# A change to a kernel

A Trainium2 kernel in raw Bass. Each change is traced through the code before it is run; then its result is given, and at the end why.

## The inputs

The reference program's inputs, by name, type and shape:

~~~text
x: float32 [6250, 128]
src: int32 [100000]
dst: int32 [100000]
L0_gnn_W: float32 [128, 128]
L0_gnn_att_src: float32 [8, 16]
L0_gnn_att_dst: float32 [8, 16]
L0_gnn_bias: float32 [128]
L0_gnn_bn_gamma: float32 [128]
L0_gnn_bn_beta: float32 [128]
L1_gnn_W: float32 [128, 128]
L1_gnn_b: float32 [128]
L1_gnn_gamma: float32 [128]
L1_gnn_beta: float32 [128]
L2_gnn_W_pre: float32 [256, 128]
L2_gnn_b_pre: float32 [128]
L2_gnn_W_post: float32 [1664, 128]
L2_gnn_b_post: float32 [128]
L2_gnn_W_lin: float32 [128, 128]
L2_gnn_b_lin: float32 [128]
L2_gnn_gamma: float32 [128]
L2_gnn_beta: float32 [128]
L3_gnn_W_l: float32 [128, 128]
L3_gnn_b_l: float32 [128]
L3_gnn_W_r: float32 [128, 128]
L3_gnn_b_r: float32 [128]
L3_gnn_att: float32 [128]
L3_gnn_bias: float32 [128]
~~~

## The kernel

This version passes the check below. Parts that the changes do not touch are left out, as marked.

~~~python
import concourse.bass as bass
from concourse import mybir
from contextlib import ExitStack
import math
F32, I32, BF16 = mybir.dt.float32, mybir.dt.int32, mybir.dt.bfloat16
ALU, ACT, AX = mybir.AluOpType, mybir.ActivationFunctionType, mybir.AxisListType
P = 128
D = 128
N = 6250
E = 100000
TILES = -(-N // P)
LAST = N - (TILES - 1) * P
# ... lines 13 to 15 left out
GROUP = 8
GROUPS = -(-(CHUNKS + TILES - 1) // GROUP)
STEPS = GROUPS * GROUP
IT = -(-(STEPS + GROUP) // P)
SPAD = IT * P
SLOTS = GROUP * P
BIG = 1e38
HEADS, HF = 8, 16
# ... lines 24 to 27 left out
SRC_ROWS = 125
SRC_COLS = E // SRC_ROWS
# ... lines 30 to 35 stand in the diff
CH = 4
NCH = -(-TILES // CH)
PNA_PARTS = 13
def whole_program_tensors(nc, ctx):
    g = {"retired": None}
    def sb(name, shape, dt):
# ... lines 42 to 47 stand in the diff
    sb("iota_col", [P, 1], F32)
    sb("ones", [P, P], F32)
    sb("mhalf", [P, P], F32)
# ... lines 51 to 57 stand in the diff
    sb("cnt", [P, TILES], F32)
    sb("X", [P, TILES, D], F32)
    sb("end_idx", [P, TILES], I32)
# ... lines 61 to 71 left out
    sb("att", [D, 1], F32)
# ... lines 73 to 90 left out
def wait(eng, sem, value):
    if isinstance(value, int) and value <= 0:
        return
    eng.wait_ge(sem, value)
def wait_alone(eng, sem, value, stood):
    if isinstance(value, int) and value <= 0:
        return
    eng.wait_ge(sem, value)
    if not isinstance(value, int):
        eng.sem_inc(stood, 1)
# ... lines 101 to 106 left out
def in_groups_of_four(eng, body):
    rounds = GROUPS // 4
    for b in range(4):
        body(b, 0, b)
    with eng.Fori(1, rounds - 1) as i:
        for b in range(4):
            body(4 * i + b, i, b)
    for b in range(4):
        body(4 * (rounds - 1) + b, rounds - 1, b)
# ... lines 116 to 119 left out
def load_tiles(nc, engine, row, lo, n, top=TILES - 1):
    _, vals = nc.values_load_multi_w_load_instructions(
        row[0:1, bass.ds(lo, n)], engines=[engine], min_val=0, max_val=top,
        skip_runtime_bounds_check_because="the row is clamped to the last tile when it is built")
    return vals
def load_slots(nc, engine, g, lo):
    _, vals = nc.values_load_multi_w_load_instructions(
# ... lines 127 to 132 stand in the diff
    return vals
class Semaphores:
# ... lines 135 to 137 left out
    def __call__(self, name):
        self.all.append(self.held.enter_context(self.nc.semaphore(self.prefix + name)))
# ... lines 140 to 148 left out
def build_steps(nc, g, x, src, dst, w, H0, XPA, lo_f, hi_f):
    with ExitStack() as ctx:
        def sb(name, shape, dt):
            return ctx.enter_context(nc.sbuf_tensor(name, shape, dt))
        sem = Semaphores(nc, g, "")
# ... lines 154 to 168 left out
        before = sb("before", [P, IT, SPAD], BF16)
# ... lines 170 to 186 left out
        b_first = sb("b_first", [P, IT, P], BF16)
        carried = sb("carried", [P, IT], F32)
# ... lines 189 to 195 stand in the diff
        row_stats = sb("row_stats", [P, TILES, 6], F32)
        row_mv = sb("row_mv", [P, TILES, 2], F32)
# ... lines 198 to 200 left out
        ps_c = ctx.enter_context(nc.psum_tensor("ps_c", [P, 2, 512], F32))
# ... lines 202 to 204 left out
        HALF = SPAD // 2
# ... lines 206 to 235 left out
        copied = sem("copied")
# ... lines 237 to 241 left out
        gathered = g["gathered"][0]
# ... lines 243 to 269 left out
        with nc.Block() as block:
            @block.gpsimd
            def _(pool):
# ... lines 273 to 285 left out
                pool.affine_select(out=g["eye"][:], in_=g["eye"][:], compare_op=ALU.not_equal, fill=1.0,
                                   base=0, pattern=[[-1, P]], channel_multiplier=1).then_inc(consts, 1)
                pool.wait_ge(copied, 16 * 3)
                pool.wait_ge(v_done, 7)
                for k in range(IT):
                    pool.indirect_dma_start(
                        out=edges[:, k, :], out_offset=None, in_=g["step_rows"][:, :],
                        in_offset=bass.IndirectOffsetOnAxis(ap=chunk_i[:, k:k + 1], axis=0)).then_inc(gathered, 16)
# ... lines 294 to 300 left out
            def _(sp):
# ... lines 302 to 339 left out
                table = g["tab0"].rearrange("(t p) d -> p t d", p=P)
# ... lines 341 to 344 left out
                        for row, tile in (("row_loc", b_loc), ("row_start", b_start), ("row_end", b_end), ("row_first", b_first)):
# ... lines 346 to 383 left out
            def _(dve):
# ... lines 385 to 393 left out
                def tell_apart():
                    dve.wait_ge(raw_in, 16)
                    V.tensor_single_scalar(part, raw[:], P - 1, op=ALU.bitwise_and).then_inc(split, 1)
# ... lines 397 to 434 left out
                for h in range(2):
                    cols = slice(h * HALF, (h + 1) * HALF)
# ... lines 437 to 442 stand in the diff
                last_chunks = ps_c[64:65, :, 0:HALF].rearrange("o h (k s) -> o h k s", s=GROUP)[:, :, :, GROUP - 1]
                for r in range(4):
                    for h, width in enumerate((HALF // GROUP, GROUPS - HALF // GROUP)):
                        lo = h * (HALF // GROUP)
# ... lines 447 to 460 left out
                dve.wait_ge(gathered, 16 * IT)
# ... lines 462 to 498 left out
                step(V.tensor_scalar(b_end[:], v2[:], -BIG, None, ALU.mult))
# ... lines 500 to 505 stand in the diff
                dve.wait_ge(by_chunk_in, 16 * 3)
                V.tensor_copy(by_chunk_f[:], by_chunk[:]).then_inc(readied, 1)
                then(V.tensor_tensor(key[:], locp[:], v2[:], ALU.mult))
                for k in range(IT):
# ... lines 510 to 515 left out
                    ins = V.tensor_copy(g["chunk_src"][:, wide], ps_t[:, k % 2, 3 * P:3 * P + wide.stop - wide.start])
# ... lines 517 to 568 left out
class ResidualNorm:
    def __init__(self, nc, g, ctx, name, norm, ch, products, rows_ring, residual=True):
# ... lines 571 to 573 left out
        def sb(n, shape, dt=F32):
            return ctx.enter_context(nc.sbuf_tensor(name + n, shape, dt))
        self.sem = sem = Semaphores(nc, g, name)
# ... lines 577 to 630 left out
        V = self.nc.vector
# ... lines 632 to 648 left out
    def back(self, pe, j, rows=None):
# ... lines 650 to 665 left out
        V = self.nc.vector
# ... lines 667 to 713 left out
        self.eng, self.sem, self.n = eng, sem, before
# ... lines 715 to 717 left out
        self.eng.wait_ge(self.sem, self.n)
# ... lines 719 to 724 stand in the diff
def gat_pass(nc, g, table, destination, ACC, lo_f, hi_f):
    heads, hd, AC = HEADS, HF, ACC.shape[2]
    WC = D + heads
    ROWS = GROUP * heads
    CHANGES = GROUP + 2
    with ExitStack() as ctx:
        def sb(n, shape, dt=F32):
            return ctx.enter_context(nc.sbuf_tensor("e_" + n, shape, dt))
        def ps(n, shape):
            return ctx.enter_context(nc.psum_tensor("e_" + n, shape, F32))
        sem = Semaphores(nc, g, "e_")
        G = sb("G", [P, 4, GROUP, WC])
        LR = sb("LR", [P, 2, SLOTS], BF16)
# ... lines 738 to 776 left out
        before, beyond = ET[0:ROWS, 192:193], ET[0:ROWS, 200:201]
# ... lines 778 to 784 left out
        gathered = g["gathered"]
        base = g["rows_gathered"][:]
        locrow_in = [sem(f"locrow_in{c}") for c in range(2)]
        masks_in = [sem(f"masks_in{c}") for c in range(2)]
# ... lines 789 to 791 left out
        stood = sem("stood")
        split_done = sem("split_done")
# ... lines 794 to 820 left out
        rh_done = sem("rh_done")
# ... lines 822 to 829 left out
        with nc.Block() as block:
# ... lines 831 to 840 left out
                def body(k, i, b):
                    c = b % 2
                    wait(sp, st_done, k - 1)
                    sp.dma_start(LR[:, c, :], g["row_loc"][bass.ds(k * SLOTS, SLOTS)].partition_broadcast(P)).then_inc(locrow_in[c], 16)
                    if is_first(k):
                        for j, row in enumerate(("row_first", "row_end")):
                            sp.dma_start(edge[:, j, :], g[row][0:STEPS * P].rearrange("(s e) -> e s", e=P)[P - 1:P, :],
                                         allow_slow_non_contiguous=True).then_inc(edges_in, 16)
                    wait(sp, drop_done, k - 1)
                    for t, row in ((MS, "row_start"), (ME, "row_end"), (MF, "row_first")):
                        steps = g[row][bass.ds(k * SLOTS, SLOTS)].rearrange("(s e) -> s e", e=P)
                        sp.dma_start(t[:, c, :], steps.partition_broadcast(heads)).then_inc(masks_in[c], 16)
# ... lines 853 to 892 left out
                def body(k, i, b):
                    if not (isinstance(k, int) and k >= GROUPS - 2):
                        node_slots(k + 2, i + (b + 2) // 4, (b + 2) % 4)
                    squares(k, b, range(0, GROUP // 2))
                    factor(k)
                    squares(k, b, range(GROUP // 2, GROUP))
                    weights(k, b)
                    if not is_last(k):
                        whole_steps(k + 1, b + 1)
                    onehots(k, b)
# ... lines 903 to 1012 left out
                def body(k, i, b):
                    maxima_in_steps(k, i, b)
                    if not is_first(k):
                        weighted_rows(k - 1, (b + 3) % 4, (0, 1))
                        tiles = tiles_of(k - 1)
                    over_steps(k, b)
                    if not is_first(k):
                        weighted_rows(k - 1, (b + 3) % 4, (2, 3))
                    maxima(k, b)
                    if not is_first(k):
                        rescale(k - 1, tiles)
                        add(k - 1, tiles, range(0, 3))
                    differences(k, b)
                    if not is_first(k):
                        add(k - 1, tiles, range(3, 6))
                    factors_of_nodes(k)
                    if not is_last(k):
                        edge_scores(k + 1, i + (b + 1) // 4, (b + 1) % 4)
                    if not is_first(k):
                        add(k - 1, tiles, range(6, GROUP))
                    if not no_count(k):
                        sources_apart(k)
# ... lines 1035 to 1043 left out
            def _(pe):
# ... lines 1045 to 1073 left out
                def sums(k, b, steps):
                    if steps[0] == 0:
                        pe.wait_ge(s_done, k + 1)
                    for s in steps:
                        if s % 3 == 0:
                            wait(pe, acc_done, CHANGES * (k - 1) + 3 + min(s + 3, GROUP) if not is_first(k) else 1)
                        if s % 2 == 0:
                            pe.wait_ge(rh_done, 4 * k + s // 2 + 1)
# ... lines 1082 to 1088 left out
                def count(k):
# ... lines 1090 to 1095 left out
                pe.wait_ge(split_done, 5)
# ... lines 1097 to 1100 left out
                def body(k, i, b):
                    if not (isinstance(k, int) and k >= GROUPS - 2):
                        tiles = tiles_of(k + 2)
                    ends_of_steps(k)
                    if not is_first(k):
                        sums(k - 1, b + 1, range(0, 2))
                    states_to_steps(k)
                    if not is_first(k):
                        sums(k - 1, b + 1, range(2, 4))
                    turn_maxima(k)
                    if not is_first(k):
                        sums(k - 1, b + 1, range(4, GROUP))
                    spread_factors(k)
                    if not is_first(k) and not no_count(k - 1):
                        count(k - 1)
                    if not is_last(k):
                        turn_scores(k + 1, b + 1)
                    if not (isinstance(k, int) and k >= GROUPS - 2):
                        destinations(k + 2, b, tiles)
                in_groups_of_four(pe, body)
                sums(GROUPS - 1, GROUPS - 1, range(GROUP))
# ... lines 1122 to 1128 stand in the diff
        def sb(n, shape, dt=F32):
            return ctx.enter_context(nc.sbuf_tensor("v_" + n, shape, dt))
        sem = Semaphores(nc, g, "v_")
        G = sb("G", [P, 4, GROUP, AC + 1])
        XR = sb("XR", [P, TILES, 3, D], BF16)
        LR = sb("LR", [P, 2, SLOTS], BF16)
        ST = sb("ST", [P, 2, SLOTS], BF16)
        SQ = sb("SQ", [P, SLOTS], BF16)
# ... lines 1137 to 1158 left out
        GT = ctx.enter_context(nc.psum_tensor("v_GT", [P, SLOTS], F32))
        NX = ctx.enter_context(nc.psum_tensor("v_NX", [P, HALF * P], F32))
        NODES = ctx.enter_context(nc.psum_tensor("v_NODES", [P, 512], F32))
        ROWS = ctx.enter_context(nc.psum_tensor("v_ROWS", [P, 512], F32))
        nodes = NODES[:, 0:P]
        weights, factors = NX[:, 0:GROUP], NX[:, GROUP:2 * GROUP]
        scores, columns = ROWS[0:GROUP, 0:P], ROWS[:, P:P + GROUP]
        last_row, before = ROWS[0:1, 160:160 + GROUP], ROWS[0:GROUP, 192:193]
        gathered = g["gathered"]
        base = g["rows_gathered"][:]
        locrow_in = [sem(f"locrow_in{c}") for c in range(2)]
        masks_in = [sem(f"masks_in{c}") for c in range(2)]
        whole_in = sem("whole_in")
# ... lines 1172 to 1177 stand in the diff
        nx_done = sem("nx_done")
        nxs_done = sem("nxs_done")
# ... lines 1180 to 1198 left out
        rh_done = sem("rh_done")
# ... lines 1200 to 1204 left out
        def half(h):
            return slice(h * HALF * P, (h + 1) * HALF * P)
        with nc.Block() as block:
# ... lines 1208 to 1231 stand in the diff
                    tiles = slice(j * per, (j + 1) * per)
                    nc.scalar.copy(XR[:, tiles, 0, :], minus_xr[:, tiles, :]).then_inc(split_step, 1)
                    act.wait_ge(acc_done, j + 1)
                    nc.scalar.copy(XR[:, tiles, 1, :], minus_xr[:, tiles, :]).then_inc(split_step, 1)
                def node_slots(k, i, b):
                    c = b % 2
                    wait_alone(act, locrow_in[c], 16 * (2 * i + b // 2 + 1), stood)
                    if not isinstance(k, int) or k > 0:
                        wait_alone(act, st_done, k, stood)
                    nc.scalar.activation(SQ[:], LR[:, c, :], ACT.Square, bias=g["iota_col"][:], scale=-1.0).then_inc(sq_done, 1)
# ... lines 1242 to 1253 left out
                def weighted_rows(k, b):
# ... lines 1255 to 1258 left out
                    for s in range(GROUP):
                        wait_alone(act, mm_done, GROUP * (k - 1) + s + 1, stood)
                        nc.scalar.activation(RH[:, s, :], G[:, b, s, 0:AC], ACT.Copy, scale=PW[:, s:s + 1]).then_inc(rh_done, 1)
# ... lines 1262 to 1266 left out
                def body(k, i, b):
                    if not is_last(k):
                        destinations(k + 1, 1)
                    if not (isinstance(k, int) and k >= GROUPS - 2):
                        node_slots(k + 2, i + (b + 2) // 4, (b + 2) % 4)
                    exponentials(k)
                    weighted_rows(k, b)
                    if not (isinstance(k, int) and k >= GROUPS - 2):
                        destinations(k + 2, 0)
                in_groups_of_four(act, body)
            @block.vector
            def _(dve):
                V = nc.vector
                V.memset(state[:, 0:1], -BIG).then_inc(start, 1)
                V.tensor_copy(nodes, g["iota_row"][:]).then_inc(start, 1)
                V.tensor_scalar(att_of[:], att, 1.0 - SLOPE, None, ALU.mult).then_inc(start, 1)
                for j in range(PARTS):
                    tiles = slice(j * per, (j + 1) * per)
                    dve.wait_ge(split_step, 2 * j + 1)
# ... lines 1286 to 1292 stand in the diff
                    ins = V.tensor_scalar(others[:, h * SPAD // 2:(h + 1) * SPAD // 2], OUT[:, h, 0:SPAD // 2], g["iota_col"][:], None,
# ... lines 1294 to 1300 stand in the diff
                    wait(dve, columns_done, k)
                    V.tensor_tensor(LZ[:, half(h)], GT[:, half(h)], NXS[:, half(h)], ALU.max).then_inc(lz_done, 1)
                def maxima_in_steps(k, i, b):
                    c = b % 2
                    dve.wait_ge(masks_in[c], 48 * (2 * i + b // 2 + 1))
# ... lines 1306 to 1311 left out
                def onehots(k, b):
                    wait(dve, mm_done, GROUP * (k - 1))
                    V.tensor_tensor(S[:, b % 2], *onehot_rows(nodes, g["loc"], k), ALU.is_equal).then_inc(s_done, 1)
# ... lines 1315 to 1332 left out
                def columns_out(k, b):
                    dve.wait_ge(columns_done, k + 1)
                    V.tensor_tensor(cols[:], columns, G[:, b, :, D + 1], ALU.add).then_inc(cols_in, 1)
                def factors_of_nodes(k, b):
                    dve.wait_ge(pw_done, k + 1)
                    V.tensor_tensor(R[:, b % 2, :], PW[:, GROUP:2 * GROUP], others[:, bass.ds(k * GROUP, GROUP)], ALU.max).then_inc(r_done, 1)
# ... lines 1339 to 1353 left out
                def body(k, i, b):
                    if not is_first(k):
                        tiles = tiles_of(k - 1)
                    maxima_in_steps(k, i, b)
                    if not is_last(k):
                        larger(k + 1, 0)
                    over_steps(k, i, b)
                    onehots(k, b)
                    maxima(k, b)
                    if not is_first(k):
                        add(k - 1, b + 1, tiles, range(0, 3))
                    if not is_last(k):
                        larger(k + 1, 1)
                    if not is_first(k):
                        add(k - 1, b + 1, tiles, range(3, 6))
                    factors_of_nodes(k, b)
                    if not is_first(k):
                        add(k - 1, b + 1, tiles, range(6, GROUP))
                    if not is_last(k):
                        columns_out(k + 1, (b + 1) % 4)
# ... lines 1374 to 1377 left out
            def _(pe):
                def tiles_of(k):
                    return load_tiles(nc, mybir.EngineType.PE, g["tile_row"], k * GROUP, GROUP)
                def destinations(k, b, tiles, h):
# ... lines 1382 to 1385 left out
                    for s in range(HALF):
                        step = h * HALF + s
                        for part in range(3):
                            ins = nc.tensor.matmul(NX[:, s * P:(s + 1) * P],
                                                   XR[:, bass.ds(tiles[step], 1), part, :].rearrange("p o d -> p (o d)"),
                                                   ST[:, b % 2, step * P:(step + 1) * P], start=(part == 0), stop=(part == 2))
                    ins.then_inc(nx_done, 1)
                def turn(k, i, b, h):
                    if h == 0:
                        pe.wait_ge(gathered[b], base[b] + 16 * GROUP * (i + 1))
                    wait(pe, lz_done, 2 * (k - 1) + h + 1)
                    for s in range(h * HALF, (h + 1) * HALF):
                        ins = nc.tensor.transpose(GT[:, s * P:(s + 1) * P], G[:, b, s, 1:D + 1], g["eye"][:])
                    ins.then_inc(gt_done, 1)
# ... lines 1400 to 1421 left out
                def sums(k, b, steps):
                    if steps[0] == 0:
                        pe.wait_ge(s_done, k + 1)
                    for s in steps:
                        if s % 3 == 0:
                            wait(pe, acc_done, PARTS + 1 + GROUP * (k - 1) + min(s + 3, GROUP) if not is_first(k) else PARTS + 1)
                        pe.wait_ge(rh_done, GROUP * k + s + 1)
                        nc.tensor.matmul(OUT[:, s // 3, (s % 3) * AC:(s % 3 + 1) * AC], S[:, b % 2, s, :], RH[:, s, :],
                                         start=True, stop=True).then_inc(mm_done, 1)
                for h in range(2):
                    ins = nc.tensor.matmul(OUT[:, h, 0:SPAD // 2], g["ones"][0:1, :], g["loc"][0:1, h * SPAD // 2:(h + 1) * SPAD // 2],
# ... lines 1433 to 1439 stand in the diff
                edge_scores(0)
# ... lines 1441 to 1443 left out
                def body(k, i, b):
                    nxt, then = (k + 1, i + (b + 1) // 4, (b + 1) % 4), (k + 2, i + (b + 2) // 4, (b + 2) % 4)
                    if not is_last(k):
                        tiles = tiles_of(k + 1)
                    step_scores(k)
                    if not is_first(k):
                        sums(k - 1, b + 1, range(0, 3))
                    last_of_steps(k)
                    if not is_last(k):
                        destinations(k + 1, b + 1, tiles, 1)
                        turn(*nxt, 1)
                    before_steps(k, b)
                    if not is_first(k):
                        sums(k - 1, b + 1, range(3, GROUP))
                    if not (isinstance(k, int) and k >= GROUPS - 2):
                        tiles = tiles_of(k + 2)
                        turn(*then, 0)
                    turn_weights(k)
                    if not is_last(k):
                        edge_scores(k + 1)
                    if not (isinstance(k, int) and k >= GROUPS - 2):
                        destinations(k + 2, b, tiles, 0)
# ... lines 1466 to 1471 stand in the diff
    name = "s_"
    AC = D + 1
    PER = 3
    LAG = -(-(TILES - 1) // GROUP)
    with ExitStack() as ctx:
        sem = Semaphores(nc, g, name)
        G = ctx.enter_context(nc.sbuf_tensor(name + "G", [P, RING * GROUP, AC], F32))
        S = ctx.enter_context(nc.sbuf_tensor(name + "S", [P, 2, GROUP, P], F32))
        OUT = ctx.enter_context(nc.psum_tensor(name + "OUT", [P, 2, 3, 512], F32))
        NODES = ctx.enter_context(nc.psum_tensor(name + "NODES", [P, P], F32))
        FUSED = ctx.enter_context(nc.psum_tensor(name + "FUSED", [P, 512], F32))
        WL = ctx.enter_context(nc.sbuf_tensor(name + "WL", [P, D], F32))
# ... lines 1484 to 1488 left out
        picked = g["picked"]
# ... lines 1490 to 1495 left out
        stood = sem("p_stood")
# ... lines 1497 to 1503 left out
        with nc.Block() as block:
            @block.gpsimd
            def _(pool):
                for j in range(PICKS):
                    wait(pool, picked[j % 4], 16 * GROUP * (j // 4))
                    wait(pool, mm_done, j - RING + LAG + 1 if j >= RING else 0)
                    for c in range(j * GROUP, (j + 1) * GROUP):
                        pool.indirect_dma_start(out=G[:, c % (RING * GROUP), 0:D], out_offset=None, in_=table[:, :],
                                                in_offset=bass.IndirectOffsetOnAxis(ap=g["chunk_src"][:, c:c + 1], axis=0)).then_inc(picked[j % 4], 16)
# ... lines 1513 to 1530 left out
            def _(sp):
                clear_retired(g, sp)
                for k in range(GROUPS):
                    if k < SETTLED:
                        for r in range(min(4, k + 1)):
                            sp.wait_ge(picked[r], 16 * GROUP * ((k - r) // 4 + 1))
                    else:
                        for r, count in enumerate(load_picks(nc, mybir.EngineType.SP, g, k)):
                            wait_alone(sp, picked[r], count, stood)
                    sp.sem_inc(arrived, 1)
            @block.vector
            def _(dve):
# ... lines 1543 to 1551 left out
                V.memset(G[:, :, D:AC], 1.0).then_inc(start, 1)
                V.memset(ACC[:], 0.0).then_inc(acc_done, 1)
                V.tensor_copy(NODES[:], g["iota_row"][:]).then_inc(nodes_in, 1)
                dve.wait_ge(nodes_in, 1)
                def body(k, i, b):
                    wait(dve, mm_done, k - 1)
                    V.tensor_tensor(S[:, b], *onehot_rows(NODES, g["loc"], k), ALU.is_equal).then_inc(s_done, 1)
                    if not (isinstance(k, int) and k == 0):
                        add(k - 1, 1 - b)
# ... lines 1561 to 1564 left out
            def _(pe):
# ... lines 1566 to 1577 left out
                        nc.tensor.matmul(FUSED[:, 4 * P - 3:4 * P - 2], WT[:, len(batch(q)), :], g["att"][:], start=True, stop=True)
                        nc.tensor.matmul(FUSED[:, 4 * P - 2:4 * P - 1], b_l[:].to_broadcast([D, P]), g["att"][:], start=True, stop=True)
# ... lines 1580 to 1582 left out
                def body(k, i, b):
                    slots = load_slots(nc, mybir.EngineType.PE, g, k * GROUP)
                    wait(pe, acc_done, 1 + GROUP * (k - 1) if not isinstance(k, int) or k >= 2 else 0)
                    pe.wait_ge(s_done, k + 1)
                    pe.wait_ge(arrived, k + 1)
                    for s, slot in enumerate(slots):
                        ins = nc.tensor.matmul(OUT[:, b, s // PER, (s % PER) * AC:(s % PER + 1) * AC], S[:, b, s, :],
                                               G[:, bass.ds(slot, 1), :].rearrange("p o c -> p (o c)"), start=True, stop=True)
# ... lines 1591 to 1597 stand in the diff
    with ExitStack() as ctx:
        def sb(n, shape, dt=F32):
            return ctx.enter_context(nc.sbuf_tensor(name + n, shape, dt))
        sem = Semaphores(nc, g, name)
        G = sb("G", [P, Q, GROUP, D])
        SQ = sb("SQ", [P, 2, GROUP, D])
        S = sb("S", [P, 2, GROUP, P])
# ... lines 1605 to 1611 stand in the diff
        GT = ctx.enter_context(nc.psum_tensor(name + "GT", [P, SLOTS], F32))
        BK = ctx.enter_context(nc.psum_tensor(name + "BK", [P, 2, 512], F32))
        OUT = ctx.enter_context(nc.psum_tensor(name + "OUT", [P, 3, 512], F32))
        UPTO = ctx.enter_context(nc.psum_tensor(name + "UPTO", [P, 2, 3, TILES], F32))
        whole = sb("whole", [P, TILES], I32)
        digits_i = sb("digits_i", [P, 3, TILES], I32)
# ... lines 1618 to 1627 left out
        gathered = g["gathered"]
        base = g["rows_gathered"][:]
        masks_in = [sem(f"masks_in{b}") for b in range(4)]
        stored = [[sem(f"stored{c}{q}") for q in range(PAIRS)] for c in range(2)]
        zero_stored = sem("zero_stored")
        stood = sem("p_stood")
# ... lines 1634 to 1645 left out
        with nc.Block() as block:
            @block.gpsimd
            def _(pool):
                for k in range(GROUPS):
                    if k == 1:
                        pool.iota(tile_base[:], pattern=[[P, TILES]], base=P - 1, channel_multiplier=0).then_inc(based, 1)
                    wait(pool, pair_done, (k - Q + 1) * PAIRS)
# ... lines 1653 to 1655 left out
            def _(sp):
                clear_retired(g, sp)
                rows = extremes.rearrange("(s p) c -> p s c", p=P)
                def masks(k, b):
                    sp.dma_start(MS[:, b, :], g["row_start"][bass.ds(k * SLOTS, SLOTS)].partition_broadcast(P)).then_inc(masks_in[b], 16)
                def body(k, i, b):
                    if not (isinstance(k, int) and k >= GROUPS - 4):
                        sp.wait_ge(scanned, 2 * k + 2)
                        masks(k + 4, b)
                    for q in range(PAIRS):
                        sp.wait_ge(xb_done, PAIRS * k + q + 1)
                        sp.dma_start(rows[:, bass.ds(k * GROUP + 2 * q + 1, 2), :], XB[:, b % 2, q]).then_inc(stored[b % 2][q], 16)
# ... lines 1668 to 1677 left out
            def _(act):
# ... lines 1679 to 1702 left out
                def body(k, i, b):
                    onehots(k, b)
                    squares(k, i, b)
                    back(k, i, b)
                    if not (isinstance(k, int) and k >= GROUPS - 2):
                        minus_masks(k + 2, i + (b + 2) // 4, (b + 2) % 4)
# ... lines 1709 to 1751 left out
                def body(k, i, b):
                    c = b % 2
                    dve.wait_ge(masks_in[b], 16 * (i + 1))
                    dve.wait_ge(gt_done, k + 1)
                    dve.wait_ge(mn_done, k + 1)
                    wait(dve, bk_done, PAIRS * (k - 1))
                    for m, (mask, op) in enumerate(((MN[:, c], ALU.min), (MS[:, b, :], ALU.max))):
                        wait(dve, scanned, 2 * k)
                        V.tensor_tensor_scan(out=XT[:, c, m, :], data0=mask, data1=GT[:],
                                             initial=XT[:, 1 - c, m, SLOTS - 1:SLOTS], op0=ALU.add, op1=op).then_inc(scanned, 1)
                        if m == 0 and not is_first(k):
                            tiles = tiles_of(k - 1)
                    if not is_first(k):
                        add(k - 1, tiles, range(PAIRS))
# ... lines 1766 to 1799 left out
                def body(k, i, b):
                    if not is_first(k):
                        sums(k - 1, (b - 1) % Q, range(0, 3))
                    if not is_last(k):
                        turn(k + 1, i + (b + 1) // 4, (b + 1) % 4)
                    turn_back(k, b % 2, 0)
                    turn_back(k, b % 2, 1)
                    if not is_first(k):
                        sums(k - 1, (b - 1) % Q, range(3, PAIRS))
                    turn_back(k, b % 2, 2)
                    turn_back(k, b % 2, 3)
# ... lines 1811 to 1821 left out
def gat_to_gcn(nc, g, ACC, XPA, H0):
    with ExitStack() as ctx:
        def sb(n, shape):
            return ctx.enter_context(nc.sbuf_tensor("f0_" + n, shape, F32))
        st = ResidualNorm(nc, g, ctx, "r0_", 0, CH, False, 4)
        sem = st.sem
# ... lines 1828 to 1926 left out
def gcn_to_pna(nc, g, ACC):
    with ExitStack() as ctx:
        def sb(n, shape, dt=F32):
            return ctx.enter_context(nc.sbuf_tensor("f1_" + n, shape, dt))
        st = ResidualNorm(nc, g, ctx, "r1_", 1, CH, True, 4)
        sem = st.sem
# ... lines 1933 to 1945 left out
        with nc.Block() as block:
# ... lines 1947 to 1959 left out
            def _(sp):
                clear_retired(g, sp)
                tab2, own = (g[n].rearrange("(t p) d -> p t d", p=P) for n in ("tab2", "own2"))
# ... lines 1963 to 2022 left out
            def _(dve):
                V = nc.vector
                V.tensor_copy(g["cnt"][:], ACC[:, :, D]).then_inc(counted, 1)
                V.tensor_scalar(rs_in[:], ACC[:, :, D], 1.0, None, ALU.max).then_inc(counted, 1)
                for j in range(st.n + 3):
                    if j < st.n:
                        rows = ACC[:, st.tiles(j), 0:D]
# ... lines 2030 to 2035 left out
                for j in range(st.n + 4):
# ... lines 2037 to 2042 left out
                    if i >= 0:
                        dve.wait_ge(st.product, i + 1)
# ... lines 2045 to 2051 stand in the diff
    URING = 3
    with ExitStack() as ctx:
        def sb(n, shape, dt=F32):
            return ctx.enter_context(nc.sbuf_tensor("f2_" + n, shape, dt))
        st = ResidualNorm(nc, g, ctx, "r2_", 2, CP, True, 3, residual=False)
        sem = st.sem
        mean, sq, T = ACC[:, :, 0:D], ACC[:, :, D:2 * D], ACC[:, :, 0:D + 1]
# ... lines 2059 to 2068 stand in the diff
        rd = sb("rd", [P, TILES])
        OP = ctx.enter_context(nc.psum_tensor("f2_OP", [P, 4, 512], F32))
# ... lines 2071 to 2093 left out
        with nc.Block() as block:
            @block.gpsimd
            def _(pool):
                for j in range(st.n):
                    if j >= RING:
                        pool.wait_ge(p_turned, upto[j - RING])
                    for u in range(st.width(j)):
                        t = j * CP + u
                        pool.indirect_dma_start(out=LH[:, j % RING, u].rearrange("p m d -> p (m d)"), out_offset=None, in_=g["ends2"][:, :],
                                                in_offset=bass.IndirectOffsetOnAxis(ap=g["end_idx"][:, t:t + 1], axis=0)).then_inc(lh_in[j % RING], 16)
# ... lines 2104 to 2107 left out
            def _(sp):
# ... lines 2109 to 2118 left out
                rows = g["tab3"].rearrange("(t p) d -> p t d", p=P)
                for j in range(st.n):
                    sp.wait_ge(st.taken, j + 1)
                    sp.dma_start(rows[:, st.tiles(j), :], T[:, st.tiles(j), :]).then_inc(stored, 16)
# ... lines 2123 to 2296 left out
def layer_gat(nc, g, w):
    with ExitStack() as ctx:
        g["loc_end"] = ctx.enter_context(nc.sbuf_tensor("loc_end", [P, SPAD], F32))
        H0 = ctx.enter_context(nc.sbuf_tensor("H0", [P, TILES, D], F32))
        XPA = ctx.enter_context(nc.sbuf_tensor("XPA", [P, TILES, D + 2 * HEADS], F32))
        lo_f = ctx.enter_context(nc.sbuf_tensor("lo_f", [SRC_ROWS, SRC_COLS], BF16))
        hi_f = ctx.enter_context(nc.sbuf_tensor("hi_f", [SRC_ROWS, SRC_COLS], BF16))
        build_steps(nc, g, w["x"], w["src"], w["dst"], w, H0, XPA, lo_f, hi_f)
        ACC = ctx.enter_context(nc.sbuf_tensor("ACC0", [P, TILES, D + 2 * HEADS], F32))
        gat_pass(nc, g, g["tab0"], XPA[:, :, D + HEADS:D + 2 * HEADS], ACC, lo_f, hi_f)
        gat_to_gcn(nc, g, ACC, XPA, H0)
def layer_gcn(nc, g, w):
    with ExitStack() as ctx:
# ... lines 2310 to 2325 stand in the diff
        out_rows = sem("out_rows")
        stored = sem("stored")
        with nc.Block() as block:
            @block.vector
            def _(dve):
                V = nc.vector
                V.tensor_scalar(rd[:], ACC[:, :, 0], SOFTMAX_EPS, None, ALU.add).then_inc(denominators, 1)
# ... lines 2333 to 2335 left out
                for j in range(NCH):
# ... lines 2337 to 2341 left out
                    V.scalar_tensor_tensor(g["X"][:, tl, :], ACC[:, tl, 1:D + 1], 0.0, g["X"][:, tl, :], ALU.max, ALU.add).then_inc(out_rows, 1)
            @block.sync
            def _(sp):
                whole = (TILES - 1) * P
                rows = out[0:whole, :].rearrange("(t p) d -> p t d", p=P)
                for j in range(NCH - 1):
                    sp.wait_ge(out_rows, j + 1)
                    sp.dma_start(rows[:, j * CH:(j + 1) * CH, :], g["X"][:, j * CH:(j + 1) * CH, :]).then_inc(stored, 16)
# ... lines 2350 to 2352 left out
def gnn_kernel(nc, w, out):
    with ExitStack() as ctx:
# ... lines 2355 to 2363 stand in the diff
        'L3_gnn_W_l', 'L3_gnn_b_l', 'L3_gnn_W_r', 'L3_gnn_b_r', 'L3_gnn_att', 'L3_gnn_bias']
# ... lines 2365 to 2378 left out
~~~

## The check

Each version is built for the chip and then run in the instruction-level simulator with its race detector on. The run must end, and the outputs must be finite and agree with the reference within bounds. A version can fail by a data race, a semaphore race, a deadlock, NaN or inf, wrong values, a read of memory that it has not written, or a refusal by the build. The simulator fills memory that was never written with NaN and refuses most reads of bytes that still belong to an earlier tile.

## Change 1, to the kernel above

~~~diff
--- before.py
+++ after.py
@@ -30,6 +30,8 @@
 PICKS = -(-CHUNKS // GROUP)
 PICKED = PICKS * GROUP
 RING = 16
+CRING = 8
+XR_AT = 16 * (D + 1) + 176
 SETTLED = 12
 COUNTED = GROUP
 COUNTS = SRC_COLS // COUNTED
@@ -42,6 +44,7 @@
         g[name] = ctx.enter_context(nc.sbuf_tensor(name, shape, dt))
     g["gathered"] = [ctx.enter_context(nc.semaphore(f"gathered{b}")) for b in range(4)]
     g["rows_gathered"] = [16 * IT, 0, 0, 0]
+    g["chunks_picked"] = [0, 0, 0, 0]
     g["picked"] = [ctx.enter_context(nc.semaphore(f"picked{r}")) for r in range(4)]
     sb("eye", [P, P], F32)
     sb("iota_row", [P, P], F32)
@@ -51,7 +54,8 @@
     sb("loc", [P, SPAD], F32)
     sb("src_idx", [P, SPAD], I32)
     sb("chunk_src", [P, PICKED], I32)
-    sb("rows", [65, SPAD], I32)
+    sb("rows", [97, SPAD], I32)
+    g["copy_row"] = g["rows"][96:97, :]
     g["tile_row"], g["slot_row"] = g["rows"][0:1, :], g["rows"][32:33, :]
     g["pick_row"] = g["rows"][64:65, 0:4 * GROUPS]
     sb("rs_out", [P, TILES], F32)
@@ -127,6 +131,11 @@
         g["slot_row"][:, bass.ds(lo, GROUP)], engines=[engine], min_val=0, max_val=RING * GROUP - 1,
         skip_runtime_bounds_check_because="the row holds the low bits of the chunks' numbers")
     return vals
+def load_copies(nc, g, k):
+    _, vals = nc.values_load_multi_w_load_instructions(
+        g["copy_row"][:, k * GROUP:(k + 1) * GROUP], engines=[mybir.EngineType.SP], min_val=0, max_val=CRING * GROUP - 1,
+        skip_runtime_bounds_check_because="the row holds the low bits of the chunks' numbers")
+    return vals
 def load_picks(nc, engine, g, k):
     _, vals = nc.values_load_multi_w_load_instructions(
         g["pick_row"][:, 4 * k:4 * k + 4], engines=[engine], min_val=16 * GROUP, max_val=16 * GROUP * GROUPS)
@@ -189,7 +198,7 @@
         carried_own = sb("carried_own", [P, IT], F32)
         by_chunk = sb("by_chunk", [P, IT, P], I32)
         by_chunk_f = sb("by_chunk_f", [P, IT, P], F32)
-        slots = sb("slots", [33, SPAD], I32)
+        slots = sb("slots", [97, SPAD], I32)
         ready = sb("ready", [65, 4, GROUPS], I32)
         raw = sb("raw", [SRC_ROWS, SRC_COLS], I32)
         part = ints[0:SRC_ROWS, 0:SRC_COLS]
@@ -437,6 +446,7 @@
                     ins = V.tensor_tensor(tile_f[:, cols], iota_s[0:1, cols], ps_c[0:1, h, 0:HALF], ALU.subtract)
                 then(ins)
                 for h in range(2):
+                    V.tensor_copy(slots[96:97, h * HALF:(h + 1) * HALF], ps_c[96:97, h, 0:HALF])
                     ins = V.tensor_copy(slots[32:33, h * HALF:(h + 1) * HALF], ps_c[32:33, h, 0:HALF])
                 then(ins)
                 V.tensor_scalar(g["tile_row"][:], tile_f[:], float(TILES - 1), None, ALU.min).then_inc(consts, 1)
@@ -500,6 +510,7 @@
                 row_shift(7)
                 row_shift(8)
                 dve.wait_ge(readied, 1)
+                V.tensor_single_scalar(g["copy_row"], slots[96:97, :], CRING * GROUP - 1, op=ALU.bitwise_and)
                 V.tensor_single_scalar(g["slot_row"], slots[32:33, :], RING * GROUP - 1, op=ALU.bitwise_and).then_inc(readied, 1)
                 V.tensor_scalar(g["pick_row"].rearrange("o (k r) -> o r k", r=4), ready[64:65], 5, 7,
                                 ALU.logical_shift_right, ALU.logical_shift_left).then_inc(readied, 1)
@@ -719,6 +730,28 @@
 def gather_step(g, pool, table, out, step, gathered):
     pool.indirect_dma_start(out=out, out_offset=None, in_=table,
                             in_offset=bass.IndirectOffsetOnAxis(ap=g["src_idx"][:, step:step + 1], axis=0)).then_inc(gathered, 16)
+def pick_chunks(g, pool, table, ring, j):
+    r = j % 4
+    wait(pool, g["picked"][r], g["chunks_picked"][r] + 16 * GROUP * (j // 4) if j >= 4 else 0)
+    if j >= CRING:
+        k = j - CRING + 6
+        pool.wait_ge(g["gathered"][k % 4], g["rows_gathered"][k % 4] + 16 * GROUP * (k // 4 + 1))
+    for c in range(j * GROUP, (j + 1) * GROUP):
+        pool.indirect_dma_start(out=ring[:, c % (CRING * GROUP), :], out_offset=None, in_=table[:, :],
+                                in_offset=bass.IndirectOffsetOnAxis(ap=g["chunk_src"][:, c:c + 1], axis=0)).then_inc(g["picked"][r], 16)
+def wait_for_chunks(nc, g, sp, k, stood):
+    if k < SETTLED:
+        for r in range(min(4, k + 1)):
+            sp.wait_ge(g["picked"][r], g["chunks_picked"][r] + 16 * GROUP * ((k - r) // 4 + 1))
+    else:
+        for r, count in enumerate(load_picks(nc, mybir.EngineType.SP, g, k)):
+            wait_alone(sp, g["picked"][r], count + g["chunks_picked"][r], stood)
+def copy_steps(nc, g, sp, ring, k, out):
+    for s, slot in enumerate(load_copies(nc, g, k)):
+        sp.dma_start(out(s), ring[:, bass.ds(slot, 1), :].rearrange("p o d -> p (o d)")).then_inc(g["gathered"][k % 4], 16)
+def count_picks(g):
+    for r in range(4):
+        g["chunks_picked"][r] += 16 * GROUP * ((PICKS - 1 - r) // 4 + 1)
 def onehot_rows(nodes, loc, k):
     return (nodes[:].unsqueeze(1).to_broadcast([P, GROUP, P]),
             loc[:, bass.ds(k * GROUP, GROUP)].unsqueeze(2).to_broadcast([P, GROUP, P]))
@@ -1122,7 +1155,7 @@
         sem.retire()
         for b in range(4):
             g["rows_gathered"][b] += 16 * GROUP * (GROUPS // 4)
-def gatv2_pass(nc, g, table, minus_xr, ACC, att):
+def gatv2_pass(nc, g, table, minus_xr, ring, ACC, att):
     AC = D + 1
     HALF = GROUP // 2
     with ExitStack() as ctx:
@@ -1172,6 +1205,7 @@
         step_nodes = sem("step_nodes")
         start = sem("start")
         split_step = sem("split_step")
+        split_done = sem("split_done")
         stood = sem("stood")
         st_done = sem("st_done")
         sq_done = sem("sq_done")
@@ -1208,24 +1242,33 @@
             @block.gpsimd
             def _(pool):
                 pool.memset(G[:, :, :, 0:1], 1.0).then_inc(start, 1)
-                for k in range(GROUPS):
-                    b = k % 4
-                    wait(pool, rh_done, GROUP * (k - 3))
-                    for s in range(GROUP):
-                        gather_step(g, pool, table[:, :], G[:, b, s, 1:AC + 1], k * GROUP + s, gathered[b])
+                for j in range(PICKS):
+                    if j == 2:
+                        pool.wait_ge(split_done, 1)
+                    pick_chunks(g, pool, table, ring, j)
             @block.sync
             def _(sp):
                 clear_retired(g, sp)
                 sp.dma_start(whole[:], g["row_first"].rearrange("(s e) -> e s", e=P)[P - 1:P, :],
                              allow_slow_non_contiguous=True).then_inc(whole_in, 16)
-                def body(k, i, b):
-                    c = b % 2
+                def nodes(k):
                     wait(sp, st_done, k - 1)
-                    sp.dma_start(LR[:, c, :], g["row_loc"][bass.ds(k * SLOTS, SLOTS)].partition_broadcast(P)).then_inc(locrow_in[c], 16)
+                    sp.dma_start(LR[:, k % 2, :], g["row_loc"][k * SLOTS:(k + 1) * SLOTS].partition_broadcast(P)).then_inc(locrow_in[k % 2], 16)
+                def masks(k):
                     wait(sp, drop_done, k - 1)
                     for t, row in ((MS, "row_start"), (ME, "row_end"), (MF, "row_first")):
-                        sp.dma_start(t[:, c, :], g[row][bass.ds(k * SLOTS, SLOTS)].rearrange("(s e) -> s e", e=P)).then_inc(masks_in[c], 16)
-                in_groups_of_four(sp, body)
+                        sp.dma_start(t[:, k % 2, :], g[row][k * SLOTS:(k + 1) * SLOTS].rearrange("(s e) -> s e", e=P)).then_inc(masks_in[k % 2], 16)
+                nodes(0)
+                sp.wait_ge(start, 1)
+                for k in range(GROUPS):
+                    if k + 1 < GROUPS:
+                        nodes(k + 1)
+                    wait(sp, rh_done, GROUP * (k - 3))
+                    wait_for_chunks(nc, g, sp, k, stood)
+                    copy_steps(nc, g, sp, ring, k, lambda s: G[:, k % 4, s, 1:AC + 1])
+                    if k >= 1:
+                        masks(k - 1)
+                masks(GROUPS - 1)
             @block.scalar
             def _(act):
                 for j in range(PARTS):
@@ -1286,7 +1329,7 @@
                     V.tensor_tensor(minus_xr[:, tiles, :], minus_xr[:, tiles, :], XR[:, tiles, 0, :], ALU.subtract).then_inc(acc_done, 1)
                     dve.wait_ge(split_step, 2 * j + 2)
                     ins = V.tensor_tensor(XR[:, tiles, 2, :], minus_xr[:, tiles, :], XR[:, tiles, 1, :], ALU.subtract)
-                ins.then_inc(start, 1)
+                ins.then_inc(split_done, 1)
                 V.memset(ACC[:], 0.0).then_inc(acc_done, 1)
                 dve.wait_ge(step_nodes, 1)
                 for h in range(2):
@@ -1294,7 +1337,7 @@
                                           ALU.not_equal)
                 ins.then_inc(start, 1)
                 dve.wait_ge(whole_in, 16)
-                dve.wait_ge(start, 6)
+                dve.wait_ge(start, 5)
                 def larger(k, h):
                     dve.wait_ge(nxs_done, 2 * k + h + 1)
                     dve.wait_ge(gt_done, 2 * k + h + 1)
@@ -1433,7 +1476,8 @@
                                            start=True, stop=True)
                 ins.then_inc(step_nodes, 1)
                 tiles = tiles_of(0)
-                pe.wait_ge(start, 6)
+                pe.wait_ge(start, 5)
+                pe.wait_ge(split_done, 1)
                 for h in range(2):
                     destinations(0, 0, tiles, h)
                     turn(0, 0, 0, h)
@@ -1466,6 +1510,7 @@
                 in_groups_of_four(pe, body)
                 sums(GROUPS - 1, GROUPS - 1, range(GROUP))
         sem.retire()
+        count_picks(g)
         for b in range(4):
             g["rows_gathered"][b] += 16 * GROUP * (GROUPS // 4)
 def sum_pass(nc, g, table, ACC, w):
@@ -1591,7 +1636,8 @@
                     ins.then_inc(mm_done, 1)
                 in_groups_of_two(pe, body)
         sem.retire()
-def moments_pass(nc, g, table, extremes, ACC):
+        count_picks(g)
+def moments_pass(nc, g, table, extremes, shared, ACC):
     name = "m_"
     Q = 4
     PAIRS = GROUP // 2
@@ -1605,7 +1651,7 @@
         MS = sb("MS", [P, 4, SLOTS], BF16)
         MN = sb("MN", [P, 2, SLOTS], BF16)
         XT = sb("XT", [P, 2, 2, SLOTS])
-        XB = sb("XB", [P, 2, PAIRS, 2, 2 * D])
+        XB = shared[:, 0:2 * PAIRS * 4 * D].rearrange("p (c q s d) -> p c q s d", c=2, q=PAIRS, s=2)
         zero = sb("zero", [P, 2 * D])
         LOC = sb("LOC", [P, 2, GROUP])
         APART = sb("APART", [P, GROUP, P], BF16)
@@ -2045,7 +2091,7 @@
                         V.tensor_tensor(PD[:, st.tiles(i), :], OP[:, i % 2, 1, 0:st.width(i) * D].rearrange("p (u d) -> p u d", d=D),
                                         per_feature(g["b_pre"][:], st.width(i)), ALU.add).then_inc(st.taken, 1)
         sem.retire()
-def pna_to_gatv2(nc, g, ACC, XR):
+def pna_to_gatv2(nc, g, shared, ACC, XR):
     CP = 3
     RING = 5
     PARTS = 13
@@ -2059,10 +2105,10 @@
         OWN = sb("OWN", [P, RING, CP, D])
         HR = sb("HR", [P, RING, CP * P])
         LH = sb("LH", [P, RING, CP, 2, D])
-        M2 = sb("M2", [P, 2, CP, D])
+        M2 = shared[:, 0:2 * CP * D].rearrange("p (c t d) -> p c t d", c=2, d=D)
         HP = sb("HP", [P, 2, 4, P])
         T0 = sb("T0", [P, 2, D])
-        U = sb("U", [P, URING, D])
+        U = shared[:, 2 * CP * D:(2 * CP + URING) * D].rearrange("p (c d) -> p c d", d=D)
         s1 = sb("s1", [P, TILES])
         s2 = sb("s2", [P, TILES])
         has = sb("has", [P, TILES])
@@ -2310,16 +2356,16 @@
         ACC = ctx.enter_context(nc.sbuf_tensor("ACC1", [P, TILES, D + 1], F32))
         sum_pass(nc, g, g["tab1"], ACC, w)
         gcn_to_pna(nc, g, ACC)
-def layer_pna(nc, g, XR):
+def layer_pna(nc, g, shared, XR):
     with ExitStack() as ctx:
         ACC = ctx.enter_context(nc.sbuf_tensor("ACC2", [P, TILES, 2 * D], F32))
-        moments_pass(nc, g, g["tab2"], g["ends2"], ACC)
-        pna_to_gatv2(nc, g, ACC, XR)
-def layer_gatv2(nc, g, XR, out):
+        moments_pass(nc, g, g["tab2"], g["ends2"], shared, ACC)
+        pna_to_gatv2(nc, g, shared, ACC, XR)
+def layer_gatv2(nc, g, XR, ring, out):
     with ExitStack() as ctx:
         sem = Semaphores(nc, g, "z_")
         ACC = ctx.enter_context(nc.sbuf_tensor("ACC3", [P, TILES, D + 1], F32))
-        gatv2_pass(nc, g, g["tab3"], XR, ACC, g["att"][:])
+        gatv2_pass(nc, g, g["tab3"], XR, ring, ACC, g["att"][:])
         rd = ctx.enter_context(nc.sbuf_tensor("rd3", [P, TILES], F32))
         denominators = sem("denominators")
         divided = sem("divided")
@@ -2355,9 +2401,11 @@
         g = whole_program_tensors(nc, ctx)
         layer_gat(nc, g, w)
         layer_gcn(nc, g, w)
-        with nc.sbuf_tensor("XR3n", [P, TILES, D], F32) as XR:
-            layer_pna(nc, g, XR)
-            layer_gatv2(nc, g, XR, out)
+        with nc.sbuf_tensor("shared", [P, XR_AT + TILES * D], F32) as shared:
+            XR = shared[:, XR_AT:XR_AT + TILES * D].rearrange("p (t d) -> p t d", d=D)
+            ring = shared[:, 0:CRING * GROUP * (D + 1)].rearrange("p (c d) -> p c d", d=D + 1)
+            layer_pna(nc, g, shared, XR)
+            layer_gatv2(nc, g, XR, ring, out)
 _INS = ['x', 'src', 'dst', 'L0_gnn_W', 'L0_gnn_att_src', 'L0_gnn_att_dst', 'L0_gnn_bias', 'L0_gnn_bn_gamma',
         'L0_gnn_bn_beta', 'L1_gnn_W', 'L1_gnn_b', 'L1_gnn_gamma', 'L1_gnn_beta', 'L2_gnn_W_pre', 'L2_gnn_b_pre',
         'L2_gnn_W_post', 'L2_gnn_b_post', 'L2_gnn_W_lin', 'L2_gnn_b_lin', 'L2_gnn_gamma', 'L2_gnn_beta',
~~~

### Trace

1. Hunks in the diff's order.
 - Constants `CRING = 8` and `XR_AT = 16*129+176 = 2240`.
 - `chunks_picked`, a Python counter beside `picked`.
 - `rows` grows to 97 partitions; `copy_row` is partition 96.
 - `load_copies`: SP register loads, 8 per group.
 - `slots` grows to 97 partitions; DVE copies `ps_c[96:97]` into it, then ANDs with 63 into `copy_row`.
 - Helpers `pick_chunks`, `wait_for_chunks`, `copy_steps`, `count_picks`.
 - `gatv2_pass`: new argument `ring`, new semaphore `split_done`, Pool picks chunks, SP copies ring slots to `G`, SP loop unrolled with `nodes`/`masks`, `start` thresholds 6 to 5, a new `sp.wait_ge(start, 1)`.
 - `count_picks` after the sum and gatv2 passes.
 - `XB`, `M2`, `U`, `XR` and `ring` become views of `shared`.

2. Sizes. CHUNKS is 782 from E/P, TILES 49, GROUPS ceil(830/8) = 104, STEPS 832, IT ceil(840/128) = 7, SPAD 896, PICKS 98. `copy_row` has 896 columns and 832 are loaded, so the indices fit.

3. Do views of `shared` collide? `XR` is elements 2240 to 8511; `ring` is 0 to 64*129-1 = 8255. `XB` takes 2*4*4*128 = 4096 elements, used in the moments pass before `XR` is produced in the next pass. `M2` takes 0..767 and `U` 768..1151, below 2240. Picks 0 and 1 fill slots 0..15, elements 0..2063, below `XR`. Pick 2 begins at 2064 and waits `split_done` 1. That increment is on the last DVE subtract, which follows `dve.wait_ge(split_step, 2 * j + 2)`; both ACT copies of the last part are therefore complete, and ACT is a FIFO. The overlap with `minus_xr` closes. The final waits on the `stored` DMAs of `XB` are in left-out lines.

4. `shared` is 8512*4 = 34048 bytes against 25088 for `XR3n`: 8960 more in gatv2, 4352 more net in PNA's second half, less in moments. The total cannot be formed from the printed lines.

5. The row at partition 96. `slots[96:97]` is written from `ps_c[96:97]` by DVE, start partition 96 on both sides, int output in SBUF. The matmul's row count is left out; rows 0, 32 and 64 are read already, and the allocation is `[P, 2, 512]`. The AND writes `g["copy_row"]` without its own increment, ahead of the `slot_row` AND that increments `readied`; the reader is SP in a much later block. No failure is shown.

6. Does pick j overwrite a slot still being copied? Steps of group k use chunks from 8k-48, so chunk group j-8 can last be used by step group j-2. `k = j - CRING + 6` is j-2. Pick 8 waits group 6: `gathered[2]` at base + 256. Pick 97 waits group 95. Groups j-3 and j-4 sit on other semaphores, but picks j-1 and j-2 waited for them. At pick 8 only group 6 has been waited; groups 0..4 are covered through `rh_done` 24 before group 6 is issued, while that does not cover group 5. The DMA page of the Trainium skill says that completion on one queue is not FIFO. Does group 5 read chunk group 0? With about 16 chunks per tile on average, its first step, 40, has likely passed at most two or three boundaries, so it reads chunks near 38. The actual slots differ, unless tiles are extremely small.

7. Counts of `picked`. After the sum pass residue 0 adds 128*((97-0)//4+1) = 3200, residue 2 adds 128*(95//4+1) = 3072, matching 25 and 24 picks. Pick 4 waits base+128, pick 8 base+256; a later pick on one residue is issued only after the earlier has landed. SP group 5 waits residues 0 and 1 at base+256, 2 and 3 at base+128. These waits are unambiguous.

8. `gathered` now rises from SP copies: 8 DMAs of 16 give 128 per group, as the base totals assume. Group k+4 is issued after `rh_done` 8(k+1), so after group k was consumed; no wait for group k can be met by group k+4.

9. Deadlock? Group 6 needs picks 0..6; pick 8 needs group 6; group 8 needs pick 8; group 11 needs pick 11, which needs group 9. At SP iteration k, `nodes(k+1)` needs `st_done` k, which ACT's body k-3 supplies; `rh_done` 8(k-3) needs masks k-4, issued in iteration k-3; PE body k-3 turns group k-1, already copied. `masks(k-1)` needs drops to group k-3. For k = 1, `nodes(2)` needs `st_done` 1 from group 0. The last is `masks(103)`. No cycle.

10. `stood` is now raised by SP too. No printed line waits on it.

11. `start` in gatv2. Its printed increments are Pool `pool.memset(G[:, :, :, 0:1], 1.0).then_inc(start, 1)`; DVE memset of `state`, copy to `nodes`, scaling into `att_of`; and the last of the `others` comparison. That is five; the old sixth moved to `split_done`. DVE and PE wait for 5, the full total, so these waits need every increment.

12. The new `sp.wait_ge(start, 1)` asks for one of five. Can only one particular increment meet it? Pool's memset and DVE's three setup instructions run on separate engines, and no line orders them. Value 1 may come from Pool's memset or from DVE's memset of `state`. DVE's first increment depends on nothing of Pool's. No line between `clear_retired` and the wait ties SP to either.

13. Does this ambiguity spoil data? Pool writes column 0 of `G`, and the SP copies write columns 1..129, so the bytes are disjoint; values would stay right either way. The wait itself still has no determined source: different increments can meet it, on every schedule, since nothing orders the producers.

14. Weighing. Ring reuse, overlap with `XR`, counts and order of progress hold up. Unseen are the row 96 matmul and the space total. The fault met first is expected at `sp.wait_ge(start, 1)`, reached at the start of gatv2: a threshold below the total on a semaphore with two unordered incrementing engines. The forecast is a semaphore race; the main doubt is whether such a harmless early wait is reported.

Verdict before the run: it fails with a semaphore race (chance of passing: 32 in 100).

### Result

The version failed with a semaphore race.

~~~text
SemaphoreRace: SP (I-28134) waits for semaphore $205 v_start >= 1, which can be met by Pool (I-25535) (incremented it to 1) and also by DVE (I-42031) (incremented it to 2), DVE (I-42032) (incremented it to 3), DVE (I-42033) (incremented it to 4): on hardware the wait may pass after either.
~~~

## Trying a fix

Step 12 found this: SP's `v_start >= 1` is met by Pool's memset at 1 or DVE's setup increments, recorded as 2, 3 and 4. SP needs Pool's own semaphore; `start` then keeps DVE's four, so the DVE and PE waits fall to 4.

~~~diff
--- before.py
+++ after.py
@@ -1205,4 +1205,5 @@
         step_nodes = sem("step_nodes")
         start = sem("start")
+        ones_set = sem("ones_set")
         split_step = sem("split_step")
         split_done = sem("split_done")
@@ -1242,5 +1243,5 @@
             @block.gpsimd
             def _(pool):
-                pool.memset(G[:, :, :, 0:1], 1.0).then_inc(start, 1)
+                pool.memset(G[:, :, :, 0:1], 1.0).then_inc(ones_set, 1)
                 for j in range(PICKS):
                     if j == 2:
@@ -1260,5 +1261,5 @@
                         sp.dma_start(t[:, k % 2, :], g[row][k * SLOTS:(k + 1) * SLOTS].rearrange("(s e) -> s e", e=P)).then_inc(masks_in[k % 2], 16)
                 nodes(0)
-                sp.wait_ge(start, 1)
+                sp.wait_ge(ones_set, 1)
                 for k in range(GROUPS):
                     if k + 1 < GROUPS:
@@ -1338,5 +1339,5 @@
                 ins.then_inc(start, 1)
                 dve.wait_ge(whole_in, 16)
-                dve.wait_ge(start, 5)
+                dve.wait_ge(start, 4)
                 def larger(k, h):
                     dve.wait_ge(nxs_done, 2 * k + h + 1)
@@ -1477,5 +1478,5 @@
                 ins.then_inc(step_nodes, 1)
                 tiles = tiles_of(0)
-                pe.wait_ge(start, 5)
+                pe.wait_ge(start, 4)
                 pe.wait_ge(split_done, 1)
                 for h in range(2):
~~~

`ones_set` has one increment, so SP's wait has one source. The memset still precedes the copies, and through `gathered` the readers of `G`. The total 4 counts only printed increments, all from DVE; a left-out wait on `start` would deadlock or race. One more semaphore is needed. The ring's reuse and the run-time `picked` counts have barely been run yet, so a fault hidden there is the larger doubt; a pass is still more likely. Chance of passing: 76 in 100.

The patched version stopped with an error in the simulator.

~~~text
RuntimeError: Attempt to update semaphore #100 gathered0 but it's being used by a software dma
~~~

### A second try, on top of the first

The first fault is gone: the run no longer stops at SP's wait on `v_start`, and a fault it hid now shows. The new message says that semaphore #100, `gathered0`, was to be updated while a software DMA uses it. In `build_steps` and the earlier passes that use `gathered`, Pool's indirect DMAs raise these semaphores. The change's `copy_steps` raises the same ones by `sp.dma_start(...).then_inc(g["gathered"][k % 4], 16)`, and the Trainium skill's DMA page puts SP's DMAs on the hardware generator. SP's first group of copies meets `gathered0`. One repair is to give the copies semaphores that no Pool DMA raises, counted from 0, for all four residues. `gatv2_pass` is the place, since its PE waits, `copy_steps` and `pick_chunks` all read that list, and its PE waits and `pick_chunks` the base. `picked` is raised only by Pool and stays.

~~~diff
--- before.py
+++ after.py
@@ -1198,4 +1198,6 @@
         scores, columns = ROWS[0:GROUP, 0:P], ROWS[:, P:P + GROUP]
         last_row, before = ROWS[0:1, 160:160 + GROUP], ROWS[0:GROUP, 192:193]
+        g["gathered"] = [sem(f"rows_in{b}") for b in range(4)]
+        g["rows_gathered"] = [0, 0, 0, 0]
         gathered = g["gathered"]
         base = g["rows_gathered"][:]
~~~

Only SP's copies raise the four new semaphores, so the two kinds of DMA no longer meet on one. Group k still brings 128, and PE and the picks count from base 0. `gatv2_pass` is the last pass, so no later gather needs the old list. Four more semaphores must fit. The ring's reuse and the later `picked` waits remain untried, which keeps some doubt. Chance of passing: 77 in 100.

The patched version passed the check.

The run confirms both patches together, in the simulator and not on a chip; no run tested the second alone. They cure both faults and keep the change, for five more semaphores. Deleting `sp.wait_ge(start, 1)` may have been another cure for the first. The first try's "a left-out wait on `start` would deadlock or race" is too wide: a wait for 1 to 4 now has one source, DVE. "and the earlier passes" rests on left-out lines; `build_steps` is printed.

## Why change 1 failed

The rule for the first fault comes from its message: a wait that unordered increments can meet may pass after either. The passing kernel had no such choice, as its printed waits on `start` asked for the full total, 6.

The second fault has its own rule, read from its message and the code: the simulator refuses an update by another kind of DMA to a semaphore that a software DMA is using. The message names no engine; that the refused update is SP's copy is read from the code, and the pass with separate semaphores agrees. Before the change Pool's `gather_step` raised `gathered` in gatv2, as Pool's indirect DMAs do in `build_steps`, so no printed line changed the kind of DMA. Counts that agree do not help: the message speaks of the semaphore's use by a software DMA and not of its value.

On a chip the early pass would likely do no harm, since the bytes are disjoint and 129 fp32 columns are 516 bytes, above the 512 B under which the Trainium skill's DMA page says SDMA does read-modify-write. This is not run.

The trace in hindsight. The forecast was right, and for the real cause of the first message. Steps 11 to 13 decided it. The second fault was not foreseen: step 8 saw that `gathered` "now rises from SP copies" and checked the totals, not the kind of DMA that had raised it before. Recounted and agreeing: 8255 as the last ring element, 8960 bytes of growth, 25 and 24 picks, pick 97 waiting group 95.

Step 6 closed group 5 with "With about 16 chunks per tile", an average over all tiles; how many chunks the first tiles hold rests on the data. Step 4 left the space total open and step 5 rested on left-out matmul rows. The failing version built and its run reached gatv2, which settles the space, and the patched version's pass supports the values in row 96. The doubt in step 14 whether a harmless early wait is reported is settled: it is.

To carry over. When a wait is added on an existing semaphore below its total, list every increment and its engine. An increment that the wait did not count is safe when it is ordered after the wait, or after the increments that the wait counted; when it is ordered after neither and can meet the wait in place of a counted one, the checker here reports a race even though the bytes behind the wait are disjoint. When a DMA moves from Pool to SP, check also which kind of DMA has raised its semaphore before, in earlier passes too.
